# A change to a kernel

A Trainium2 kernel in raw Bass. Each change is traced through the code before it is run; then its result is given, and at the end why.

## The inputs

From the reference program:

~~~python
kernel_name = 'mk_seq_preln_d1_jaxref_r4_4c0f5b'
~~~

The reference program's inputs, by name, type and shape:

~~~text
L0_attn_x: float32 [2, 4096, 256]
L0_attn_Wq: float32 [256, 256]
L0_attn_Wk: float32 [256, 256]
L0_attn_Wv: float32 [256, 256]
L0_attn_Wo: float32 [256, 256]
L0_attn_Wf1: float32 [256, 16]
L0_attn_Wf2: float32 [16, 256]
L0_attn_Wg1: float32 [256, 16]
L0_attn_Wg2: float32 [16, 256]
L0_attn_norm_weight: float32 [256]
L0_ffn_w_q: float32 [256, 2048]
L0_ffn_bn_gamma: float32 [2048]
L0_ffn_bn_beta: float32 [2048]
L0_ffn_keys: float32 [8, 64, 2, 128]
L0_ffn_down_embed: float32 [4096, 256]
L0_ffn_up_embed: float32 [4096, 256]
~~~

## The kernel

This version passes the check below. Parts that the changes do not touch are left out, as marked.

~~~python
import concourse.bass as bass
from concourse import mybir
from contextlib import ExitStack
BATCH, SEQ, E = 2, 4096, 256
HEADS, D = 16, 16
P = 128
TOKENS = BATCH * SEQ
EG = E // P
TILE = 512
SUB = TILE // P
STEPS = SEQ // TILE
LN_EPS = 1e-5
FH, KD, TOPK, KEYS = 8, 128, 8, 64
QG = 2 * FH
QC = QG * KD
SIMS = QG * KEYS
EHI, ELO = 128, 32
CAND = 20
PAIRS = P // 2
NQ = 4
# ... lines 21 to 27 stand in the diff
SIM_STEPS = 14
ROUNDER = 1.5 * 2.0 ** 23
SMALLEST = 2.0 ** -100
SUBTILES = TOKENS // P
f32 = mybir.dt.float32
f16 = mybir.dt.float16
bf16 = mybir.dt.bfloat16
u32 = mybir.dt.uint32
ALU = mybir.AluOpType
ACT = mybir.ActivationFunctionType
AX = mybir.AxisListType
PP_STEPS = 13
QUAD = 32
# ... lines 41 to 44 left out
def inner(ap, n):
    if len(ap.shape) == 2:
        return ap.rearrange("p (a o) -> p a o", o=1).broadcast_to([ap.shape[0], ap.shape[1], n])
    return ap.rearrange("p a (b o) -> p a b o", o=1).broadcast_to([*ap.shape, n])
def pairs(eng, dst, a, b):
    eng.tensor_tensor(dst[:, :, 0:8], inner(a[:, :, 0], 8), b[:, :, 0:8], ALU.add)
    eng.tensor_tensor(dst[:, :, 8:12], inner(a[:, :, 1], 4), b[:, :, 0:4], ALU.add)
    for r in (2, 3):
        eng.tensor_tensor(dst[:, :, 8 + 2 * r:10 + 2 * r], inner(a[:, :, r], 2), b[:, :, 0:2], ALU.add)
    eng.tensor_tensor(dst[:, :, 16:20], a[:, :, 4:8], inner(b[:, :, 0], 4), ALU.add)
def attention(nc, x, wq, wk, wv, wo, wf1, wf2, wg1, wg2, norm_w, c_ident, c_sel, c_red, c_bm, down, x1_dram, x2t_dram,
# ... lines 56 to 59 left out
    with ExitStack() as ctx:
        def sb(name, shape, dt=f32):
            return ctx.enter_context(nc.sbuf_tensor(name, shape, dt))
        def ps(name, shape):
            return ctx.enter_context(nc.psum_tensor(name, shape, f32))
        def sem(name):
            return ctx.enter_context(nc.semaphore(name))
# ... lines 67 to 77 left out
        w_parts = [sb(f"w_parts{k}", [P, 2, EG, w.shape[2]], f16) for k, w in enumerate(w_all)]
# ... lines 79 to 97 left out
        xt = sb("xt", [P, 2, EG, TILE], f16)
# ... lines 99 to 121 left out
        x2t = sb("x2t", [P, SUB, 2 * EG, P], f16)
        pp = [ps(f"pp{i}", [P, TILE]) for i in range(2)]
        vb = [ps(f"vb{i}", [P, TILE]) for i in range(2)]
        o_ps = ps("o_ps", [P, TILE])
        fb = ps("fb", [P, TILE])
        pm = ps("pm", [P, EG, TILE])
# ... lines 128 to 174 left out
        def none_before(n):
            return isinstance(n, int) and n == 0
# ... lines 177 to 183 left out
        def _(sp):
# ... lines 185 to 207 left out
            def stack(n, b):
                if not (isinstance(n, int) and n < 2):
                    sp.wait_ge(s_vb, (n - 1) * UNITS)
                sp.wait_ge(s_vsplit, n + 1)
                for q in range(4):
                    for part in range(3):
                        sp.dma_start(v_s[b][part * QUAD:(part + 1) * QUAD, q],
                                     v_p[q * QUAD:(q + 1) * QUAD, part]).then_inc(s_vs, 16)
# ... lines 216 to 218 left out
            sp.dma_start(stage[:], down.rearrange("(p l) c -> p l c", l=ELO)).then_inc(s_down, 16)
# ... lines 220 to 298 left out
        def _(act):
            def evac(n, b, step, out, func, scale=1.0):
                act.wait_ge(s_ppfull, n * PP_STEPS + step + 1)
                nc.scalar.activation(out, pp[(b * PP_STEPS + step) % 2][0:out.shape[0], :], func,
# ... lines 303 to 319 left out
            def turned(n, b):
                for c in range(EG):
                    evac(n, b, c, xt[:, 0, c, :], ACT.Copy, XSCALE)
            def values(n, b):
# ... lines 324 to 326 left out
                for g in range(EG):
                    act.wait_ge(s_ppfull, n * PP_STEPS + 3 + g)
                    bank = pp[(b * PP_STEPS + 2 + g) % 2]
                    nc.scalar.activation(v_f[:, g, :], bank[:], ACT.Copy, scale=w_scl[:, 4:5])
                    nc.scalar.activation(v_p[:, 0, g, :], bank[:], ACT.Copy, scale=w_scl[:, 4:5]).then_inc(s_ppfree, 1)
                evac(n, b, 4, low[:], ACT.Copy, w_scl[0:48, 5:6])
            def second_part(n):
                for g in range(EG):
                    act.wait_ge(s_vr, n * EG + g + 1)
                    nc.scalar.activation(v_p[:, 1, g, :], v_r[:, g, :], ACT.Copy).then_inc(s_v2, 1)
# ... lines 337 to 345 left out
            def forget(n, b, g):
                if not (none_before(n) and g == 0):
                    act.wait_ge(s_scan, n * UNITS + g * D)
                nc.scalar.activation(fb[:], f_s[b][:, g, :], ACT.Copy).then_inc(s_fb, 1)
            def tail_sq(n, g):
                act.wait_ge(s_og, n * EG + g + 1)
                ts = slice(g * TILE, (g + 1) * TILE)
# ... lines 353 to 358 left out
            def tail_x2t(n):
                if not none_before(n):
                    act.wait_ge(s_x2st, n * 16)
                for c in range(EG):
                    act.wait_ge(s_x2tp, n * EG + c + 1)
                    i = nc.scalar.activation(x2t[:, :, c, :], pm[:, c, :].rearrange("p (s t) -> p s t", t=P), ACT.Copy,
# ... lines 365 to 396 left out
            for k, w in enumerate(w_all):
                nc.scalar.activation(w_parts[k][:, 0], w[:], ACT.Copy, scale=w_scl[:, k:k + 1]).then_inc(s_wh, 1)
# ... lines 399 to 417 left out
        def _(dve):
# ... lines 419 to 470 left out
            def tail_ogn(n, g):
                if g == 0:
                    dve.wait_ge(s_rms, n + 1)
                ts = slice(g * TILE, (g + 1) * TILE)
                nc.vector.tensor_tensor(og[:, ts], og[:, ts], sq[:, ts], ALU.mult).then_inc(s_ogn, 1)
            def tail_x1(n, half):
# ... lines 477 to 481 left out
                ss = slice(2 * half, 2 * half + 2)
                i = nc.vector.tensor_tensor(x1[:, ss, :].rearrange("p s e -> p (s e)"), pm[:, half, :],
                                            x_res[:, ss, :].rearrange("p s e -> p (s e)"), ALU.add)
# ... lines 485 to 580 left out
        def _(pe):
# ... lines 582 to 588 left out
            def pp_bank(n, b, step):
                if step >= 2 or not none_before(n):
                    pe.wait_ge(s_ppfree, n * PP_STEPS + step - 1)
                return pp[(b * PP_STEPS + step) % 2]
            def head(n, b, step, halves=(0, 1)):
                bank = pp_bank(n, b, step) if 0 in halves else pp[(b * PP_STEPS + step) % 2]
                if step < 2:
                    pe.wait_ge(s_xn, n + 1)
                    for s in range(SUB):
                        i = nc.tensor.transpose(bank[:, s * P:(s + 1) * P], xn[:, s, step * P:(step + 1) * P], ident[:])
                elif step < 9:
                    if step == 2 and 0 in halves:
# ... lines 601 to 603 left out
                    k = 0 if step < 4 else 1 if step == 4 else 2 if step < 7 else 3
                    g = step - (2, 4, 5, 7)[k]
                    cols = slice(0, 48) if step == 4 else slice(g * P, (g + 1) * P)
                    for c in halves:
                        for wpart, xpart in ((0, 0), (0, 1), (1, 0)):
                            i = nc.tensor.matmul(bank[0:cols.stop - cols.start, :], w_parts[k][:, wpart, c, cols],
                                                 xt[:, xpart, c, :], start=c == 0 and wpart == xpart,
                                                 stop=c == EG - 1 and wpart == 1)
                else:
                    if step == 9:
                        pe.wait_ge(s_ppfree, n * PP_STEPS + 5)
                    g = (step - 9) % EG
                    r = 0 if step < 11 else 32
# ... lines 617 to 690 left out
            for step in range(PP_STEPS):
                head(0, 0, step)
# ... lines 693 to 711 left out
def fold(nc, fw_q, gamma, beta, keys, up, c_route, cacc, stage, res):
    m_w, m_c, ones3, ident, down_t, up_s, iota, iotav, iotac, fold_f, sides, scl = res
    with ExitStack() as ctx:
        def sb(name, shape, dt=f32):
            return ctx.enter_context(nc.sbuf_tensor(name, shape, dt))
        def ps(name, shape):
            return ctx.enter_context(nc.psum_tensor(name, shape, f32))
        def sem(name):
            return ctx.enter_context(nc.semaphore(name))
        fq = sb("fq", [P, EG, QC])
        kn = sb("kn", [KEYS, FH, 2, KD])
        kt = sb("kt", [P, QG, KEYS])
        kts = sb("kts", [P, QG, KEYS])
        wt = sb("wt", [P, QG, E])
        yw = sb("yw", [P, 2, 2, E])
        gam = sb("gam", [P, QG])
        bet = sb("bet", [P, QG])
# ... lines 729 to 731 left out
        var = sb("var", [P, QG])
        mean = sb("mean", [P, QG])
        mh = sb("mh", [P, QG])
        s_bn = sb("s_bn", [P, QG])
        cst = sb("cst", [P, QG])
        cst3 = sb("cst3", [P, QG, 3])
        mf = sb("mf", [P, EG, SIMS])
        cf = sb("cf", [3, SIMS])
        cr = sb("cr", [3, SIMS])
        c1 = sb("c1", [3, SIMS], bf16)
        c2 = sb("c2", [3, SIMS], bf16)
        c3 = sb("c3", [3, SIMS], bf16)
        route = sb("route", [P, ROUTE])
# ... lines 745 to 748 left out
        bank = [ps(f"fb{i}", [P, 512]) for i in range(4)]
        ps_mx = ps("ps_mx", [P, 512])
# ... lines 751 to 773 left out
        NKEYT = QG // 8
        NWT = QG // 2
        NDT = EG * ELO // 4
        BY_ACT = NKEYT + NWT
        NUP = 4
        @block.sync
        def _(sp):
# ... lines 781 to 784 left out
            sp.dma_start(route[:], c_route).then_inc(s_ld, 16)
            sp.wait_ge(s_de, NDT)
            sp.dma_start(stage[:], up.rearrange("(p l) c -> p l c", l=ELO)).then_inc(s_up, 16)
# ... lines 788 to 794 left out
        def _(act):
            for j in range(NKEYT):
                act.wait_ge(s_pe, j + 1)
                nc.scalar.activation(kt[:, j * 8:j * 8 + 8, :].rearrange("p a b -> p (a b)"), bank[j % 2][:],
                                     ACT.Copy).then_inc(s_ea, 1)
            for j in range(NWT):
                act.wait_ge(s_pe, NKEYT + j + 1)
                nc.scalar.activation(wt[:, j * 2:j * 2 + 2, :].rearrange("p a b -> p (a b)"), bank[(NKEYT + j) % 2][:],
                                     ACT.Copy).then_inc(s_ea, 1)
            act.wait_ge(s_ds, 1)
            for j in range(NDT):
                act.wait_ge(s_de, j + 1)
                c, l4 = j % EG, j // EG
                nc.scalar.activation(down_t[:, 0, c, l4 * 4:l4 * 4 + 4, :].rearrange("p a b -> p (a b)"),
                                     bank[2 + j % 2][:], ACT.Copy, scale=scl[:, 0:1]).then_inc(s_dh, 1)
            for j in range(4):
                act.wait_ge(s_mm, j + 1)
                c, half = j % EG, j // EG
                nc.scalar.activation(mf[:, c, half * 512:(half + 1) * 512], bank[j][:], ACT.Copy).then_inc(s_mf, 1)
            act.wait_ge(s_us, 1)
            for j in range(NUP):
                if j == 1:
                    act.wait_ge(s_ms, 1)
                    nc.scalar.activation(m_w[:, 0], mf[:], ACT.Copy, scale=scl[:, 2:3]).then_inc(s_mh, 1)
                ls = slice(j * ELO // NUP, (j + 1) * ELO // NUP)
                nc.scalar.activation(up_s[:, 0, ls], stage[:, ls], ACT.Copy, scale=scl[:, 4:5]).then_inc(s_uh, 1)
        @block.tensor
        def _(pe):
            step = [0]
            def take(i):
                i.then_inc(s_pe, 1)
                step[0] += 1
            def free():
                if 2 <= step[0] < BY_ACT + 2:
                    pe.wait_ge(s_ea, step[0] - 1)
                elif step[0] >= 2:
                    pe.wait_ge(s_ev, step[0] - 1 - BY_ACT)
                return bank[step[0] % 2]
            def largest(k):
                pe.wait_ge(s_mx, k + 1)
                nc.tensor.transpose(ps_mx[0:1, 0:P], mx[:, 2:3], ident[:]).then_inc(s_mt, 1)
                pe.wait_ge(s_sc, k + 1)
                nc.tensor.matmul(ps_mx[:, 256:258], onesr[:], mx1[:, 2:4], start=True, stop=True).then_inc(s_bc, 1)
            largest(0)
            pe.wait_ge(s_ld, 16 * LOADS)
            for j in range(NKEYT):
                b = free()
                for i in range(8):
                    g = j * 8 + i
                    last = nc.tensor.transpose(b[:, i * KEYS:(i + 1) * KEYS], kn[:, g % FH, g // FH, :], ident[0:KEYS, 0:KEYS])
# ... lines 845 to 866 left out
            pe.wait_ge(s_ev, step[0] - BY_ACT)
# ... lines 868 to 882 left out
            for g in range(QG):
# ... lines 884 to 888 left out
            pe.wait_ge(s_ev, step[0] - BY_ACT)
            pe.wait_ge(s_dl, NDT)
            for j in range(4):
                c, half = j % EG, j // EG
                for i in range(8):
                    g = half * 8 + i
                    last = nc.tensor.matmul(bank[j][:, i * KEYS:(i + 1) * KEYS], wt[:, g, c * P:(c + 1) * P], kts[:, g, :],
                                            start=True, stop=True)
                last.then_inc(s_mm, 1)
            largest(1)
            for half in range(2):
                pe.wait_ge(s_mf, half + 1)
                for i in range(8):
                    g = half * 8 + i
                    last = nc.tensor.matmul(bank[half][0:3, i * KEYS:(i + 1) * KEYS], cst3[:, g, :], kt[:, g, :],
                                            start=True, stop=True)
                last.then_inc(s_mm, 1)
            largest(2)
        @block.vector
        def _(dve):
            step = [BY_ACT]
            def full():
                dve.wait_ge(s_pe, step[0] + 1)
                step[0] += 1
                return bank[(step[0] - 1) % 2]
            def magnitude(matrix):
                nc.vector.tensor_reduce(mx[:, 2:3], matrix, AX.X, ALU.max, apply_absolute_value=True).then_inc(s_mx, 1)
            def scale(k, turn):
                dve.wait_ge(s_mt, turn + 1)
# ... lines 918 to 920 left out
                dve.drain()
                nc.vector.tensor_scalar(e1[0:1, 0:1], mx1[0:1, 1:2].bitcast(u32), 0x7F800000, None, ALU.bitwise_and)
                dve.drain()
                nc.vector.tensor_scalar(mx1[0:1, 2:3].bitcast(u32), e1[0:1, 0:1], -1.0, float((2 * 127 + 13) << 23),
                                        ALU.mult, ALU.add)
                nc.vector.tensor_scalar(mx1[0:1, 3:4].bitcast(u32), e1[0:1, 0:1], float(13 << 23), None, ALU.subtract)
                dve.drain().then_inc(s_sc, 1)
                dve.wait_ge(s_bc, turn + 1)
                return nc.vector.tensor_copy(scl[:, 2 * k:2 * k + 2], ps_mx[:, 256:258])
            nc.vector.memset(onesr[:], 1.0)
            magnitude(stage[:].rearrange("p a b -> p (a b)"))
            scale(0, 0).then_inc(s_ds, 1)
            nc.vector.tensor_scalar(mcol[:], cacc[:, :, E], 1.0 / TOKENS, None, ALU.mult).then_inc(s_v, 1)
# ... lines 934 to 941 stand in the diff
            for j in range(NDT):
                dve.wait_ge(s_dh, j + 1)
                c, l4 = j % EG, j // EG
                nc.vector.scalar_tensor_tensor(down_t[:, 1, c, l4 * 4:l4 * 4 + 4, :].rearrange("p a b -> p (a b)"),
                                               bank[2 + j % 2][:], scl[:, 0:1],
                                               down_t[:, 0, c, l4 * 4:l4 * 4 + 4, :].rearrange("p a b -> p (a b)"),
                                               ALU.mult, ALU.subtract).then_inc(s_dl, 1)
            nc.vector.tensor_copy(cacc[:, 1, 0:P], full()[:, 0:P]).then_inc(s_ev, 1)
            nc.vector.tensor_copy(mrow[0:1, :], full()[0:1, 0:E]).then_inc(s_ev, 1)
            dve.drain()
            b = full()
            nc.vector.scalar_tensor_tensor(cc[:], cacc[:, :, 0:E], 1.0 / TOKENS,
                                           b[:, 0:EG * E].rearrange("p (c e) -> p c e", e=E),
# ... lines 955 to 965 left out
            nc.vector.tensor_copy(mean[:], full()[:, 0:QG]).then_inc(s_ev, 1)
# ... lines 967 to 970 left out
            nc.vector.tensor_tensor(kts[:], kt[:], inner(s_bn[:], KEYS), ALU.mult)
# ... lines 972 to 974 left out
            nc.vector.tensor_copy(cst3[:], inner(cst[:], 3))
# ... lines 976 to 986 left out
            nc.vector.tensor_scalar(cf[:], cf[:], scl[0:3, 2:3], XSCALE, ALU.mult, ALU.mult)
# ... lines 988 to 995 left out
            nc.vector.tensor_scalar(m_c[:], c1[:], ident[0:3, 0:1], None, ALU.mult)
            dve.drain()
            nc.vector.scalar_tensor_tensor(m_c[:], c2[:], ident[0:3, 1:2], m_c[:], ALU.mult, ALU.add)
            dve.drain()
            nc.vector.scalar_tensor_tensor(m_c[:], c3[:], ident[0:3, 2:3], m_c[:], ALU.mult, ALU.add)
            for j in range(NUP):
                if j == 1:
                    dve.wait_ge(s_mh, 1)
                    nc.vector.scalar_tensor_tensor(m_w[:, 1], mf[:], scl[:, 2:3], m_w[:, 0], ALU.mult, ALU.subtract)
                dve.wait_ge(s_uh, j + 1)
                ls = slice(j * ELO // NUP, (j + 1) * ELO // NUP)
                nc.vector.scalar_tensor_tensor(up_s[:, 1, ls], stage[:, ls], scl[:, 4:5], up_s[:, 0, ls],
                                               ALU.mult, ALU.subtract)
            nc.vector.tensor_scalar(scl[:, 6:7], scl[:, 1:2], 1.0 / XSCALE, None, ALU.mult)
            nc.vector.tensor_scalar(scl[:, 7:8], scl[:, 3:4], 1.0 / XSCALE, None, ALU.mult)
            nc.vector.tensor_scalar(scl[:, 8:9], scl[:, 0:1], GSCALE, None, ALU.mult)
            nc.vector.scalar_tensor_tensor(scl[:, 9:10], scl[:, 1:2], 1.0 / (GSCALE * PSCALE), scl[:, 5:6], ALU.mult, ALU.mult)
def experts(nc, x1_dram, x2t_dram, out, stage, res):
    m_w, m_c, ones3, ident, down_t, up_s, iota, iotav, iotac, fold_f, sides, scl = res
    x1_v = x1_dram.rearrange("(m p) e -> p m e", p=P)
    x2t_v = x2t_dram.rearrange("m p k t -> p m k t")
    with ExitStack() as ctx:
        def sb(name, shape, dt=f32):
            return ctx.enter_context(nc.sbuf_tensor(name, shape, dt))
        def ps(name, shape):
            return ctx.enter_context(nc.psum_tensor(name, shape, f32))
        def sem(name):
            return ctx.enter_context(nc.semaphore(name))
        xs = [sb(f"exs{i}", [P, 2, EG, P], f16) for i in range(2)]
        xt = [sb(f"ext{i}", [P, 2, EG, P], f16) for i in range(2)]
# ... lines 1026 to 1031 stand in the diff
        i8 = sb("i8", [P, QG, TOPK], u32)
        ix = sb("ix", [P, FH, TOPK])
        iy = sb("iy", [P, FH, TOPK])
        cand = sb("cand", [P, FH, CAND])
        code = sb("code", [P, FH, CAND])
        top = sb("top", [P, FH, TOPK])
        pos = sb("pos", [P, FH, TOPK], u32)
        posh = sb("posh", [P, FH, TOPK], f16)
        oh = sb("oh", [P, FH, TOPK, CAND], f16)
        ohc = sb("ohc", [P, FH, TOPK, CAND])
        ex = sb("ex", [P, FH, TOPK])
        rs = sb("rs", [P, FH])
        pf = sb("pf", [P, FH, TOPK])
        ecode = sb("ecode", [P, FH * TOPK])
# ... lines 1046 to 1068 stand in the diff
        s_oh = sem("e_oh")
        s_dec = sem("e_dec")
        s_ohc = sem("e_ohc")
        s_ec = sem("e_ec")
        s_pf = sem("e_pf")
        s_rt = sem("e_rt")
        s_rtp = sem("e_rtp")
        s_tr = sem("e_tr")
        s_rtt = sem("e_rtt")
        s_uh = sem("e_uh")
        s_oc = sem("e_oc")
        s_a = sem("e_a")
        s_g = sem("e_g")
        s_h = sem("e_h")
        s_gh = sem("e_gh")
        s_gp = sem("e_gp")
# ... lines 1085 to 1091 stand in the diff
        def later(it, i, k):
            return it + (i + k) // 2, (i + k) % 2
        def early(m):
            return isinstance(m, int) and m < 2
        def passes(eng, period):
            def body(it, first, left):
                for i in range(2):
                    period(it * 2 + i, it, i, first and i == 0, left - i)
            body(0, True, SUBTILES)
            with nc.Fori(1, SUBTILES // 2 - 2, engines=bass.OrderedEngineSet([eng.engine]), hint_back_edge=True) as it:
                body(it, False, SUBTILES)
            body(SUBTILES // 2 - 2, False, 4)
            body(SUBTILES // 2 - 1, False, 2)
        block = ctx.enter_context(nc.Block())
# ... lines 1106 to 1112 stand in the diff
                reach(sp, s_h, (m - 1) * AG)
                sp.dma_start(xt[i][:].rearrange("p a c t -> p (a c t)"),
                             x2t_v[:, bass.ds(m, 1), :, :].rearrange("p m k t -> p (m k t)")).then_inc(s_xt[i], 16)
            def load_x1(m, i):
                reach(sp, s_y, m - 1)
                sp.dma_start(x1[i][:], x1_v[:, bass.ds(m, 1), :].rearrange("p m e -> p (m e)")).then_inc(s_x1[i], 16)
            def store(m, i):
                sp.wait_ge(s_y, m + 1)
                sp.dma_start(out[bass.ts(m, P), :], y[i][:]).then_inc(s_st, 16)
            load_xs(0, 0)
            load_xs(1, 1)
            load_xt(0, 0)
            load_xt(1, 1)
            load_xs(2, 0)
            load_xs(3, 1)
            def period(m, it, i, first, left):
                if left > 2:
                    load_xt(m + 2, i)
                if left > 4:
# ... lines 1132 to 1136 left out
            store(SUBTILES - 2, 0)
            store(SUBTILES - 1, 1)
            sp.wait_ge(s_st, 16 * SUBTILES)
        @block.gpsimd
        def _(pool):
            def decode(m):
                pool.wait_ge(s_simu, m + 1)
                nc.gpsimd.tensor_tensor(held_p[:], held_q[:], held_q[:], ALU.mult)
                nc.gpsimd.tensor_scalar(ix[:], i8[:, 0:FH, :], float(KEYS), None, ALU.mult)
                nc.gpsimd.tensor_copy(iy[:], i8[:, FH:QG, :])
# ... lines 1147 to 1149 left out
            def lookup(m, half):
                if half == 0:
                    pool.wait_ge(s_oh, m + 1)
                    reach(pool, s_ec, m)
                hs = slice(half * FH // 2, (half + 1) * FH // 2)
                nc.gpsimd.tensor_tensor(ohc[:, hs], oh[:, hs], code[:, hs].rearrange("p h (o c) -> p h o c", o=1).broadcast_to(
                    [P, FH // 2, TOPK, CAND]), ALU.mult).then_inc(s_ohc, 1)
            def routed(m):
                pool.wait_ge(s_ec, m + 1)
                pool.wait_ge(s_pf, m + 1)
                reach(pool, s_rtp, m)
                nc.gpsimd.tensor_tensor(held_p[:], held_q[:], held_q[:], ALU.mult)
                nc.gpsimd.tensor_copy(rt[:, 2], pf[:].rearrange("p h k -> p (h k)"))
                nc.gpsimd.tensor_scalar(eh[:], ecode[:], 1.0 / ELO, None, ALU.mult)
                pool.drain()
                nc.gpsimd.tensor_tensor(rt[:, 3], pf[:].rearrange("p h k -> p (h k)"), rt[:, 2], ALU.subtract)
                nc.gpsimd.tensor_scalar(eh[:], eh[:], -(ELO - 1) / (2.0 * ELO), ROUNDER, ALU.add, ALU.add)
# ... lines 1167 to 1170 left out
                nc.gpsimd.tensor_scalar(el[:], eh[:], float(ELO), None, ALU.mult)
                pool.drain()
                nc.gpsimd.tensor_tensor(rt[:, 1], ecode[:], el[:], ALU.subtract).then_inc(s_rt, 1)
            def low(m, i, j, left):
                pool.wait_ge(s_gp, m * AG + j + 1)
                if left > 1 or j < 4:
                    if j % 2:
                        pool.wait_ge(s_oc, NQ * m + j // 2 + 3)
                    else:
                        pool.wait_ge(s_uh, NQ * m + j // 2 + 3)
                ts = slice(j * 16, (j + 1) * 16)
                nc.gpsimd.tensor_tensor(gp[i][:, 1, :, ts], gh[i][:, j], gp[i][:, 0, :, ts], ALU.subtract).then_inc(s_gl, 1)
# ... lines 1183 to 1190 left out
            def period(m, it, i, first, left):
                if left > 2:
                    lookup(m + 2, 0)
                low(m, i, 0, left)
                if left > 2:
                    lookup(m + 2, 1)
                low(m, i, 1, left)
                if left > 2:
                    routed(m + 2)
                low(m, i, 2, left)
                low(m, i, 3, left)
                if left > 3:
                    decode(m + 3)
                for j in range(4, AG):
                    low(m, i, j, left)
            passes(pool, period)
        @block.scalar
        def _(act):
            def softmax_exp(m):
                act.wait_ge(s_top, m + 1)
                nc.scalar.activation(ex[:], ex[:], ACT.Exp, scale=scl[:, 7:8]).then_inc(s_exp, 1)
            def pad(m):
                act.wait_ge(s_rt, m + 1)
                reach(act, s_tr, m)
# ... lines 1215 to 1226 stand in the diff
                    reach(act, s_gl, (m - 1) * AG)
                nc.scalar.activation(gh[i][:, :, 4 * j:4 * j + 4, :].rearrange("p k l t -> p l k t"),
                                     ps_h[j % 2][:].rearrange("p l (k t) -> p l k t", t=16),
                                     ACT.Gelu_apprx_tanh, scale=scl[:, 6:7]).then_inc(s_gh, 1)
            def high(m, i, j):
                act.wait_ge(s_g, m * AG + j + 1)
                if j == 0:
# ... lines 1234 to 1247 stand in the diff
                for j in range(AG):
# ... lines 1249 to 1255 stand in the diff
                    if left > 3 and j == 5:
                        softmax_exp(m + 3)
                    if left > 2 and j == 7:
                        pad(m + 2)
            passes(act, period)
        @block.tensor
        def _(pe):
            def sims(m, it, i, lo, hi):
                if lo == hi:
# ... lines 1265 to 1287 stand in the diff
                if j == 0:
                    pe.wait_ge(s_xt[i], it * 16 + 16)
                reach(pe, s_gh, m * AG + j - 1)
                for k in range(4):
                    out_k, l = ps_h[j % 2][:, k, :], 4 * j + k
                    for c in range(EG):
                        nc.tensor.matmul(out_k, down_t[:, 0, c, l, :], xt[i][:, 0, c, :], start=c == 0, stop=False)
                        nc.tensor.matmul(out_k, down_t[:, 0, c, l, :], xt[i][:, 1, c, :], start=False, stop=False)
# ... lines 1296 to 1312 stand in the diff
                    pe.wait_ge(s_gl, m * AG + AG)
                    reach(pe, s_y, m)
                for l in range(4 * j, 4 * j + 4):
                    nc.tensor.matmul(ps_o[:, 0:E], gp[i][:, 0, l, :], up_s[:, 0, l, :], start=l == 0, stop=False)
                    nc.tensor.matmul(ps_o[:, 0:E], gp[i][:, 0, l, :], up_s[:, 1, l, :], start=False, stop=False)
                    last = nc.tensor.matmul(ps_o[:, 0:E], gp[i][:, 1, l, :], up_s[:, 0, l, :], start=False, stop=l == ELO - 1)
                if j == AG - 1:
                    last.then_inc(s_o, 1)
            sims(0, 0, 0, 0, SIM_STEPS)
# ... lines 1322 to 1328 stand in the diff
                if not early(m):
                    combine(m - 2, i, AG - 1)
# ... lines 1331 to 1337 stand in the diff
                        hidden(m + 1, *later(it, i, 1), j)
# ... lines 1339 to 1363 stand in the diff
                for h in range(FH):
                    nc.vector.max(top[:, h, :], cand[:, h, :])
                dve.drain()
                nc.vector.tensor_tensor(ex[:], top[:], inner(top[:, :, 0], TOPK), ALU.subtract).then_inc(s_top, 1)
            def places(m):
                for h in range(FH):
                    nc.vector.max_index(pos[:, h, :], top[:, h, :], cand[:, h, :])
            def marks(m):
                dve.drain()
                nc.vector.tensor_copy(posh[:], pos[:])
                dve.drain()
                reach(dve, s_ohc, 2 * m)
                nc.vector.tensor_tensor(oh[:], inner(posh[:], CAND),
                                        iotac[:].rearrange("p (o a c) -> p o a c", o=1, a=1).broadcast_to([P, FH, TOPK, CAND]),
                                        ALU.is_equal).then_inc(s_oh, 1)
            def normal(m):
# ... lines 1380 to 1384 left out
                reach(dve, s_rt, m)
                nc.vector.scalar_tensor_tensor(pf[:], ex[:], PSCALE, inner(rs[:], TOPK), ALU.mult, ALU.mult).then_inc(s_pf, 1)
            def experts_of(m):
                dve.wait_ge(s_ohc, 2 * m + 2)
                reach(dve, s_rt, m)
                nc.vector.tensor_reduce(ecode[:].rearrange("p (h k) -> p h k", k=TOPK), ohc[:], AX.X, ALU.add).then_inc(s_ec, 1)
            def whole(table):
                n = table.shape[1]
                return table[:].rearrange("p (o b d) -> p o b d", o=1, d=DUP).broadcast_to([P, CP, n // DUP, DUP])
            def along(c, row, n):
                return rtt[c][:, row].rearrange("p b (o d) -> p b o d", o=1).broadcast_to([P, CP, n // DUP, DUP])
            def split(ap):
                return ap.rearrange("p b (n d) -> p b n d", d=DUP)
            def high_hot(m, c):
                dve.wait_ge(s_rtt, NQ * m + c + 1)
# ... lines 1400 to 1414 stand in the diff
                dve.wait_ge(s_x1[i], it * 16 + 16)
# ... lines 1416 to 1424 stand in the diff
                normal(m)
                marks(m)
                if m < 2:
                    experts_of(m)
            high_hot(0, 0)
            low_hot(0, 0)
            high_hot(0, 1)
            low_hot(0, 1)
            def period(m, it, i, first, left):
                gate(m, i, 0)
# ... lines 1435 to 1456 stand in the diff
                    best(m + 3)
                if left > 1:
                    high_hot(m + 1, 0)
                gate(m, i, 5)
                if left > 3:
                    places(m + 3)
                if left > 1:
                    low_hot(m + 1, 0)
                gate(m, i, 6)
                if left > 3:
                    normal(m + 3)
                    marks(m + 3)
                if left > 1:
                    high_hot(m + 1, 1)
                gate(m, i, 7)
                if left > 1:
                    low_hot(m + 1, 1)
            passes(dve, period)
            finish(SUBTILES - 2, SUBTILES // 2 - 1, 0)
            finish(SUBTILES - 1, SUBTILES // 2 - 1, 1)
def build(nc, x, wq, wk, wv, wo, wf1, wf2, wg1, wg2, norm_w, fw_q, gamma, beta, keys, down, up,
          c_ident, c_sel, c_red, c_bm, c_route, out):
    x1_dram = nc.dram_tensor("x1_dram", (TOKENS, E), f32, kind="Internal").ap()
    x2t_dram = nc.dram_tensor("x2t_dram", (SUBTILES, P, 2 * EG, P), f16, kind="Internal").ap()
    with ExitStack() as ctx:
        cacc = ctx.enter_context(nc.sbuf_tensor("cacc", [P, EG, E + 1], f32))
        ident = ctx.enter_context(nc.sbuf_tensor("ident", [P, P], f32))
        stage = ctx.enter_context(nc.sbuf_tensor("stage", [P, ELO, E], f32))
        attention(nc, x, wq, wk, wv, wo, wf1, wf2, wg1, wg2, norm_w, c_ident, c_sel, c_red, c_bm, down, x1_dram, x2t_dram,
                  cacc, ident, stage)
        def sb(name, shape, dt=f32):
            return ctx.enter_context(nc.sbuf_tensor(name, shape, dt))
        res = (
            sb("m_w", [P, 2, EG, SIMS], f16),
            sb("m_c", [3, SIMS], bf16),
            sb("ones3", [3, P], bf16),
            ident,
# ... lines 1494 to 1500 stand in the diff
            sb("scl", [P, 10]),
        )
        fold(nc, fw_q, gamma, beta, keys, up, c_route, cacc, stage, res)
        experts(nc, x1_dram, x2t_dram, out.rearrange("b t e -> (b t) e"), stage, res)
INPUTS = ["L0_attn_x", "L0_attn_Wq", "L0_attn_Wk", "L0_attn_Wv", "L0_attn_Wo", "L0_attn_Wf1", "L0_attn_Wf2", "L0_attn_Wg1",
          "L0_attn_Wg2", "L0_attn_norm_weight", "L0_ffn_w_q", "L0_ffn_bn_gamma", "L0_ffn_bn_beta", "L0_ffn_keys",
          "L0_ffn_down_embed", "L0_ffn_up_embed"]
def constants():
    import numpy as np
    k, m = np.arange(P)[:, None, None], np.arange(P)[None, None, :]
    dv = np.arange(D)[None, :, None]
    row, i = np.arange(3 * QUAD)[:, None, None] % QUAD, np.arange(4)[None, :, None]
    sel = (row // 4 == m // D) & (row % 4 == i)
    red = (k // D == m // D) & (m % D == dv)
    bm = np.arange(P)[:, None] // D == np.arange(P)[None, :] // D
# ... lines 1516 to 1523 stand in the diff
    f = np.float32
    return {
        "c_ident": np.eye(P, dtype=f),
        "c_sel": sel.reshape(3 * QUAD, -1).astype(f),
        "c_red": red.reshape(P, -1).astype(f) * f(D ** -0.5),
        "c_bm": bm.astype(f) * f(1.0 / D),
        "c_route": route.astype(f),
    }
def kernel(**inputs):
    import numpy as np
    import concourse.bacc as bacc
    from concourse.bass_utils import run_bass_kernel_spmd
    nc = bacc.Bacc("TRN2", target_bir_lowering=False, num_devices=1)
    arrays = {f"in_{n}": np.ascontiguousarray(inputs[n]) for n in INPUTS} | constants()
    wv = arrays["in_L0_attn_Wv"].reshape(E, EG, HEADS // EG, 4, 4).transpose(0, 1, 3, 2, 4)
    arrays["in_L0_attn_Wv"] = np.ascontiguousarray(wv.reshape(E, E))
# ... lines 1540 to 1544 left out
~~~

## The check

Each version is built for the chip and then run in the instruction-level simulator with its race detector on. The run must end, and the outputs must be finite and agree with the reference within bounds. A version can fail by a data race, a semaphore race, a deadlock, NaN or inf, wrong values, a read of memory that it has not written, or a refusal by the build. The simulator fills memory that was never written with NaN and refuses most reads of bytes that still belong to an earlier tile.

## Change 1, to the kernel above

~~~diff
--- before.py
+++ after.py
@@ -21,7 +21,7 @@
 CP = PAIRS // NQ
 DUP = 16
 AG = P // 16
-ROUTE = EHI + 2 * ELO + PAIRS + 2 + CAND
+ROUTE = EHI + ELO + PAIRS + 2 + CAND
 XSCALE = 1024.0
 PSCALE = 16384.0
 GSCALE = 2.0 ** -24
@@ -934,8 +934,8 @@
             dve.wait_ge(s_ld, 16 * LOADS)
             nc.vector.memset(ones3[:], 1.0)
             nc.vector.tensor_copy(iota[:], route[:, 0:EHI])
-            nc.vector.tensor_copy(iotav[:], route[:, EHI:EHI + 2 * ELO])
-            nc.vector.tensor_copy(fold_f[:], route[:, EHI + 2 * ELO:EHI + 2 * ELO + PAIRS])
+            nc.vector.tensor_copy(iotav[:], route[:, EHI:EHI + ELO])
+            nc.vector.tensor_copy(fold_f[:], route[:, EHI + ELO:EHI + ELO + PAIRS])
             nc.vector.tensor_copy(sides[:], route[:, ROUTE - CAND - 2:ROUTE - CAND])
             nc.vector.tensor_copy(iotac[:], route[:, ROUTE - CAND:ROUTE])
             dve.drain()
@@ -1026,6 +1026,7 @@
         x1 = [sb(f"ex1{i}", [P, E]) for i in range(2)]
         y = [sb(f"ey{i}", [P, E]) for i in range(2)]
         held = sb("held", [P, 1])
+        held_i = sb("held_i", [P, 1])
         held_p = sb("held_p", [P, 1])
         held_q = sb("held_q", [P, 1])
         s8 = sb("s8", [P, QG, TOPK])
@@ -1046,23 +1047,26 @@
         eh = sb("eh", [P, FH * TOPK])
         el = sb("el", [P, FH * TOPK])
         rt = sb("rt", [P, 4, FH * TOPK], f16)
+        ss = [sb(f"ss{i}", [P, SIMS]) for i in range(2)]
+        rtf = sb("rtf", [P, 4, PAIRS], f16)
         rtp = sb("rtp", [P, 4, 2, FH * TOPK], f16)
         rtt = [sb(f"rtt{c}", [P, 4, CP, DUP], f16) for c in range(NQ)]
         uh = [sb(f"uh{c}", [P, CP, EHI], f16) for c in range(NQ)]
-        vl = [sb(f"vl{c}", [P, 2, CP, 2 * ELO], f16) for c in range(NQ)]
+        vl = [sb(f"vl{c}", [P, 2, CP, ELO], f16) for c in range(NQ)]
         gp = [sb(f"gp{i}", [P, 2, ELO, P], f16) for i in range(2)]
         gh = [stage[:].rearrange("p (i l) (b t) -> p i (l b) t", i=2, t=P)[:, i].rearrange(
             "p (k l) (b t) -> p k (l b) t", k=AG, t=16) for i in range(2)]
-        ps_s = ps("ps_s", [P, SIMS])
+        ps_s = ps("ps_s", [P, 512])
         ps_h = [ps(f"ps_h{i}", [P, 4, P]) for i in range(2)]
-        ps_a = [ps(f"ps_a{i}", [P, 2, 8, ELO]) for i in range(2)]
-        ps_t = ps("ps_t", [P, 512])
+        ps_a = [ps(f"ps_a{i}", [P, 2, 8, ELO]) for i in range(4)]
         ps_o = ps("ps_o", [P, 512])
         s_xs = [sem(f"e_xs{i}") for i in range(2)]
         s_xt = [sem(f"e_xt{i}") for i in range(2)]
         s_x1 = [sem(f"e_x1{i}") for i in range(2)]
         s_st = sem("e_st")
-        s_sim = sem("e_sim")
+        s_simh = sem("e_simh")
+        s_ss = sem("e_ss")
+        s_rtf = sem("e_rtf")
         s_simu = sem("e_simu")
         s_top = sem("e_top")
         s_exp = sem("e_exp")
@@ -1085,7 +1089,7 @@
         s_gl = sem("e_gl")
         s_o = sem("e_o")
         s_y = sem("e_y")
-        SIM_AT = (0, 0, 0, 0, 0, 0, 5, 10, SIM_STEPS)
+        SIM_AT = (0, 4, 7, 7, 7, 7, 11, 14, SIM_STEPS)
         def reach(eng, sem_, n):
             if not (isinstance(n, int) and n <= 0):
                 eng.wait_ge(sem_, n)
@@ -1106,7 +1110,7 @@
         @block.sync
         def _(sp):
             def load_xs(m, i):
-                reach(sp, s_sim, m - 1)
+                reach(sp, s_simh, 2 * m - 2)
                 sp.dma_start(xs[i][:].rearrange("p a c t -> p (a c t)"),
                              x2t_v[:, bass.ds(m, 1), :, :].rearrange("p m k t -> p (m k t)")).then_inc(s_xs[i], 16)
             def load_xt(m, i):
@@ -1215,12 +1219,17 @@
                 for b in range(2):
                     last = nc.scalar.activation(rtp[:, :, b, :], rt[:], ACT.Copy, scale=sides[:, b:b + 1])
                 last.then_inc(s_rtp, 1)
+            def similar(m, i, side):
+                act.wait_ge(s_simh, 2 * m + side + 1)
+                reach(act, s_simu, m - 1)
+                nc.scalar.activation(ss[i][:, side * 512:(side + 1) * 512], ps_s[:], ACT.Copy).then_inc(s_ss, 1)
+            def folded(m):
+                act.wait_ge(s_tr, m + 1)
+                nc.scalar.activation(rtf[:].rearrange("p a b -> p (a b)"), ps_s[:, 0:4 * PAIRS], ACT.Copy).then_inc(s_rtf, 1)
             def turned(m, c):
-                if c == 0:
-                    act.wait_ge(s_tr, m + 1)
+                act.wait_ge(s_rtf, m + 1)
                 reach(act, s_oc, NQ * (m - 1) + c + 1)
-                part = ps_t[:, 0:4 * PAIRS].rearrange("p (a b) -> p a b", a=4)[:, :, c * CP:(c + 1) * CP]
-                nc.scalar.activation(rtt[c][:], inner(part, DUP), ACT.Copy).then_inc(s_rtt, 1)
+                nc.scalar.activation(rtt[c][:], inner(rtf[:, :, c * CP:(c + 1) * CP], DUP), ACT.Copy).then_inc(s_rtt, 1)
             def gelu(m, i, j):
                 act.wait_ge(s_h, m * AG + j + 1)
                 if j == 0:
@@ -1234,14 +1243,23 @@
                     reach(act, s_o, m - 1)
                 ts = slice(j * 16, (j + 1) * 16)
                 nc.scalar.activation(gp[i][:, 0, :, ts], gh[i][:, j], ACT.Copy).then_inc(s_gp, 1)
+            for side in range(2):
+                similar(0, 0, side)
             for j in range(AG):
                 gelu(0, 0, j)
+            for side in range(2):
+                similar(1, 1, side)
             softmax_exp(0)
             pad(0)
+            folded(0)
+            for side in range(2):
+                similar(2, 0, side)
             softmax_exp(1)
             turned(0, 0)
             turned(0, 1)
             turned(0, 2)
+            for side in range(2):
+                similar(3, 1, side)
             pad(1)
             softmax_exp(2)
             def period(m, it, i, first, left):
@@ -1249,7 +1267,11 @@
                     high(m, i, j)
                     if j == 1:
                         turned(m, 3)
+                    if left > 4 and j in (2, 7):
+                        similar(m + 4, i, j // 7)
                     if left > 1:
+                        if j == 3:
+                            folded(m + 1)
                         if j in (3, 5, 7):
                             turned(m + 1, j // 2 - 1)
                         gelu(m + 1, 1 - i, j)
@@ -1265,23 +1287,26 @@
                     return
                 if lo == 0:
                     pe.wait_ge(s_xs[i], it * 16 + 16)
-                    reach(pe, s_simu, m)
+                    reach(pe, s_ss, 2 * m)
                 for step in range(lo, hi):
+                    if step == 7:
+                        reach(pe, s_rtf, m - 2)
+                        pe.wait_ge(s_ss, 2 * m + 1)
                     side, k = step // 7, step % 7
                     cols = slice(side * 512, (side + 1) * 512)
                     if k == 0:
-                        last = nc.tensor.matmul(ps_s[:, cols], ones3[:], m_c[:, cols], start=True, stop=False)
+                        last = nc.tensor.matmul(ps_s[:], ones3[:], m_c[:, cols], start=True, stop=False)
                     else:
                         c, (xpart, wpart) = (k - 1) // 3, ((0, 0), (0, 1), (1, 0))[(k - 1) % 3]
-                        last = nc.tensor.matmul(ps_s[:, cols], xs[i][:, xpart, c, :], m_w[:, wpart, c, cols], start=False,
+                        last = nc.tensor.matmul(ps_s[:], xs[i][:, xpart, c, :], m_w[:, wpart, c, cols], start=False,
                                                 stop=k == 6)
-                if hi == SIM_STEPS:
-                    last.then_inc(s_sim, 1)
-            def turn(m):
+                    if k == 6:
+                        last.then_inc(s_simh, 1)
+            def turn(m, taken):
                 pe.wait_ge(s_rtp, m + 1)
-                reach(pe, s_rtt, NQ * m)
+                pe.wait_ge(s_ss, taken)
                 for q in range(4):
-                    last = nc.tensor.matmul(ps_t[:, q * PAIRS:(q + 1) * PAIRS], rtp[:, q].rearrange("p b k -> p (b k)"), fold_f[:],
+                    last = nc.tensor.matmul(ps_s[:, q * PAIRS:(q + 1) * PAIRS], rtp[:, q].rearrange("p b k -> p (b k)"), fold_f[:],
                                             start=True, stop=True)
                 last.then_inc(s_tr, 1)
             def hidden(m, it, i, j):
@@ -1296,17 +1321,27 @@
                         last = nc.tensor.matmul(out_k, down_t[:, 1, c, l, :], xt[i][:, 0, c, :], start=False,
                                                 stop=c == EG - 1)
                 last.then_inc(s_h, 1)
+            def gate_row(j, n, b, part):
+                c, p = j // 2, j % 2 * 8 + n
+                rows = slice(b * FH * TOPK, (b + 1) * FH * TOPK)
+                return nc.tensor.matmul(ps_a[j % 4][:, b, n, :], uh[c][rows, p, :], vl[c][rows, part, p, :], start=part == 0,
+                                        stop=part == 1)
             def weights(m, j):
-                c = j // 2
                 if j % 2 == 0:
-                    pe.wait_ge(s_oc, NQ * m + c + 1)
-                reach(pe, s_g, m * AG + j - 1)
+                    pe.wait_ge(s_oc, NQ * m + j // 2 + 1)
+                reach(pe, s_g, m * AG + j - 3)
+                before = j > 0 or not (isinstance(m, int) and m == 0)
                 for n in range(8):
-                    p = (j % 2) * 8 + n
-                    to = ps_a[j % 2][:, :, n, :]
                     for part in range(2):
-                        last = nc.tensor.matmul(to, uh[c][:, p, :], vl[c][:, part, p, :].rearrange("p (b l) -> p b l", l=ELO),
-                                                start=part == 0, stop=part == 1)
+                        gate_row(j, n, 0, part)
+                        if before:
+                            last = gate_row((j - 1) % AG, n, 1, part)
+                if before:
+                    last.then_inc(s_a, 1)
+            def weights_end():
+                for n in range(8):
+                    for part in range(2):
+                        last = gate_row(AG - 1, n, 1, part)
                 last.then_inc(s_a, 1)
             def combine(m, i, j):
                 if j == 0:
@@ -1322,7 +1357,8 @@
             for j in range(AG):
                 hidden(0, 0, 0, j)
             sims(1, 0, 1, 0, SIM_STEPS)
-            turn(0)
+            turn(0, 4)
+            pe.wait_ge(s_rtf, 1)
             sims(2, 1, 0, 0, SIM_STEPS)
             sims(3, 1, 1, 0, SIM_STEPS)
             def period(m, it, i, first, left):
@@ -1331,7 +1367,7 @@
                 for j in range(AG):
                     weights(m, j)
                     if left > 1 and j == 3:
-                        turn(m + 1)
+                        turn(m + 1, 2 * m + 9 if left > 4 else 2 * SUBTILES)
                     if left > 4:
                         sims(m + 4, *later(it, i, 4), SIM_AT[j], SIM_AT[j + 1])
                     if left > 1:
@@ -1339,25 +1375,26 @@
                     if j and not first:
                         combine(m - 1, 1 - i, j - 1)
             passes(pe, period)
+            weights_end()
             combine(SUBTILES - 2, 0, AG - 1)
             for j in range(AG):
                 combine(SUBTILES - 1, 1, j)
         @block.vector
         def _(dve):
-            def largest(m):
-                dve.wait_ge(s_sim, m + 1)
+            def largest(m, i):
+                dve.wait_ge(s_ss, 2 * m + 2)
                 nc.vector.memset(held[:], 0.0)
                 for g in range(QG):
-                    nc.vector.max(s8[:, g, :], ps_s[:, g * KEYS:(g + 1) * KEYS])
+                    nc.vector.max(s8[:, g, :], ss[i][:, g * KEYS:(g + 1) * KEYS])
             def sums(m):
                 dve.drain()
                 pairs(nc.vector, cand, s8[:, 0:FH, :], s8[:, FH:QG, :])
-            def indices(m, lo, hi):
+            def indices(m, i, lo, hi):
                 if lo == 0:
                     reach(dve, s_dec, m)
-                    nc.vector.memset(held[:], 0.0)
+                    nc.vector.memset(held_i[:], 0.0)
                 for g in range(lo, hi):
-                    last = nc.vector.max_index(i8[:, g, :], s8[:, g, :], ps_s[:, g * KEYS:(g + 1) * KEYS])
+                    last = nc.vector.max_index(i8[:, g, :], s8[:, g, :], ss[i][:, g * KEYS:(g + 1) * KEYS])
                 if hi == QG:
                     last.then_inc(s_simu, 1)
             def best(m):
@@ -1400,15 +1437,15 @@
                 reach(dve, s_a, (m - 1) * AG + 2 * c + 2)
                 nc.vector.tensor_tensor(split(uh[c][:]), whole(iota), along(c, 0, EHI), ALU.is_equal).then_inc(s_uh, 1)
             def low_hot(m, c):
-                nc.vector.tensor_tensor(split(vl[c][:, 1]), whole(iotav), along(c, 1, 2 * ELO), ALU.is_equal)
-                dve.drain()
-                nc.vector.tensor_tensor(split(vl[c][:, 0]), split(vl[c][:, 1]), along(c, 2, 2 * ELO), ALU.mult)
-                nc.vector.tensor_tensor(split(vl[c][:, 1]), split(vl[c][:, 1]), along(c, 3, 2 * ELO), ALU.mult).then_inc(s_oc, 1)
+                nc.vector.tensor_tensor(split(vl[c][:, 1]), whole(iotav), along(c, 1, ELO), ALU.is_equal)
+                dve.drain()
+                nc.vector.tensor_tensor(split(vl[c][:, 0]), split(vl[c][:, 1]), along(c, 2, ELO), ALU.mult)
+                nc.vector.tensor_tensor(split(vl[c][:, 1]), split(vl[c][:, 1]), along(c, 3, ELO), ALU.mult).then_inc(s_oc, 1)
             def gate(m, i, j):
                 dve.wait_ge(s_a, m * AG + j + 1)
                 if j == 0:
                     dve.wait_ge(s_gh, m * AG + AG)
-                nc.vector.scalar_tensor_tensor(gh[i][:, j], ps_a[j % 2][:].rearrange("p b n l -> p l (b n)"), scl[:, 8:9],
+                nc.vector.scalar_tensor_tensor(gh[i][:, j], ps_a[j % 4][:].rearrange("p b n l -> p l (b n)"), scl[:, 8:9],
                                                gh[i][:, j], ALU.mult, ALU.mult).then_inc(s_g, 1)
             def finish(m, it, i):
                 dve.wait_ge(s_o, m + 1)
@@ -1416,9 +1453,9 @@
                 reach(dve, s_st, m * 16)
                 nc.vector.scalar_tensor_tensor(y[i][:], ps_o[:, 0:E], scl[:, 9:10], x1[i][:], ALU.mult, ALU.add).then_inc(s_y, 1)
             for m in range(3):
-                largest(m)
+                largest(m, m % 2)
                 sums(m)
-                indices(m, 0, QG)
+                indices(m, m % 2, 0, QG)
                 dve.drain()
                 best(m)
                 places(m)
@@ -1435,22 +1472,22 @@
                 if not early(m):
                     finish(m - 2, *later(it, i, -2))
                 if left > 3:
-                    largest(m + 3)
+                    largest(m + 3, 1 - i)
                 high_hot(m, 2)
                 gate(m, i, 1)
                 if left > 3:
                     sums(m + 3)
-                    indices(m + 3, 0, 8)
+                    indices(m + 3, 1 - i, 0, 8)
                 low_hot(m, 2)
                 gate(m, i, 2)
                 if left > 2:
                     experts_of(m + 2)
                 if left > 3:
-                    indices(m + 3, 8, 11)
+                    indices(m + 3, 1 - i, 8, 11)
                 high_hot(m, 3)
                 gate(m, i, 3)
                 if left > 3:
-                    indices(m + 3, 11, QG)
+                    indices(m + 3, 1 - i, 11, QG)
                 low_hot(m, 3)
                 gate(m, i, 4)
                 if left > 3:
@@ -1494,7 +1531,7 @@
             sb("down_t", [P, 2, EG, ELO, EHI], f16),
             sb("up_s", [P, 2, ELO, E], f16),
             sb("iota", [P, EHI], f16),
-            sb("iotav", [P, 2 * ELO], f16),
+            sb("iotav", [P, ELO], f16),
             sb("iotac", [P, CAND], f16),
             sb("fold_f", [P, PAIRS], f16),
             sb("sides", [P, 2]),
@@ -1516,8 +1553,8 @@
     tok, second = np.arange(P), np.arange(P) % 16 // 8
     route = np.zeros((P, ROUTE))
     route[:, 0:EHI] = np.arange(EHI)
-    route[:, EHI:EHI + 2 * ELO] = np.arange(2 * ELO) - ELO * (tok[:, None] >= FH * TOPK)
-    route[:, EHI + 2 * ELO:EHI + 2 * ELO + PAIRS] = (tok // 16 * 8 + tok % 8)[:, None] == np.arange(PAIRS)
+    route[:, EHI:EHI + ELO] = np.arange(ELO)
+    route[:, EHI + ELO:EHI + ELO + PAIRS] = (tok // 16 * 8 + tok % 8)[:, None] == np.arange(PAIRS)
     route[:, ROUTE - CAND - 2] = second == 0
     route[:, ROUTE - CAND - 1] = second == 1
     route[:, ROUTE - CAND:] = np.arange(CAND)
~~~

### Trace

1. Hunks in order.
   - `ROUTE` shrinks by 32, and `iotav`/`fold_f` read moved columns of `route`.
   - `held_i`, `ss` (2 × 4096 B) and `rtf` (512 B) are added, and `vl` is halved.
   - PSUM: `ps_s` takes one bank, `ps_a` four, and `ps_t` is gone.
   - `s_sim` becomes `s_simh`, `s_ss` and `s_rtf`; `SIM_AT` changes.
   - SP: `load_xs` waits on `s_simh`.
   - ACT: `similar` and `folded` are new, `turned` reads `rtf`, and prologue and period calls are added.
   - PE: `sims` waits per side, `turn` writes `ps_s`, and `gate_row`, `weights` and `weights_end` split each gate group over two row halves.
   - DVE: `largest`/`indices` read `ss`, `low_hot` uses width `ELO`, and `gate` reads `ps_a[j % 4]`.
   - Host: the `route` constants change.

2. Space. PSUM: `ps_s` 512 fp32 is 1 bank, `ps_h` 2, `ps_a` 4 (2·8·32·4 = 2048 B each), `ps_o` 1, so 8 of 8. SBUF in the experts phase: outer tensors and `res` come to 2056+512+32768+8192+2048+256+32768+32768+256+64+40+128+8+40 = 111904 B. The phase's own tensors come to 96432 B, with `gp` 32768, `uh` 16384, and `rtt`, `vl`, `ss` 8192 each. The total is 208336 B against about 212,800, so about 4,500 B remain; small-tensor padding does not use that up. The net growth is about 450 B.

3. Route layout. 128+32+64+2+20 = 246 columns. The host writes `np.arange(ELO)` at 128:160 and the fold matrix at 160:224, and the copies use the same slices. Formerly the 64-wide `iotav` masked one half per row. Now `rows = slice(b * FH * TOPK, ...)` selects rows 0:64 or 64:128, giving the same products. `whole(iotav)` yields [P,16,2,16], matching `along(c, 1, ELO)`, and the output layout `[:, b, n, :]` is unchanged for `gate`.

4. Does `s_a` still mean a finished group? `weights(0,0)` increments nothing, and `weights(0,1)` finishes gate 0 with count 1. `weights(m,j)` brings the count to 8m+j, after b=1 of group j-1. `gate(m,j)` waits 8m+j+1, supplied by `weights(m,j+1)`; `gate(m,7)` gets it from `weights(m+1,0)`, and for m=63 from `weights_end` (512). `high_hot(m,c)` waits `(m - 1) * AG + 2 * c + 2`, so both halves of `uh[c]` have been read, including the late read in `weights(m,0)` of c=3.

5. Bank reuse in `ps_a`. `reach(pe, s_g, m * AG + j - 3)` proves gate j-4 done before bank j%4 is rewritten. While DVE reads bank j, PE writes j+1 and later up to j+3. No DVE/PE meeting remains.

6. Do `start` flags disturb interleaved groups? Order for one n: (j,b0,part0), (j-1,b1,part0), (j,b0,part1), (j-1,b1,part1). The two chains are in different banks, and the PSUM page makes the clear per bank. Each pair ends before the next n starts in its bank.

7. Different row tiles in one bank is the sharper question. The PSUM page warns about it. Within a call the two tiles hit different banks. Tile 64 reaches bank j only in the next call. `hidden` or `combine`, full-array matmuls, lie between calls, except at m=63, j=0→1. There `gate_row(0,7,0,1)` is followed by (7,7,b1), (1,0,b0), then (0,0,b1) in bank 0. The (1,0,b0) matmul shares row tile 0 with the first, and the TensorE page has matmuls start and end in program order. Tile 64's write therefore starts after the earlier stream has passed; drain overlap is a small residual doubt.

8. `ps_s` in a middle period, m=10 (item 14). PE j=0: `reach(pe, s_ss, 2 * m)` is 28, so item 13's sides are both copied. j=1 ends step 6 and `s_simh` becomes 29. ACT j=2 copies side 0, making `s_ss` 29. PE j=3: `turn(11, 29)` waits exactly that before overwriting. ACT j=3 `folded(11)` makes `s_rtf` 12. PE j=5, step 7: `reach(pe, s_rtf, m - 2)` is 12 and `s_ss` ≥ 29. j=6 makes `s_simh` 30, and ACT j=7 copies side 1. All handovers are ordered.

9. Does that cycle block? ACT's j=2 copy follows `high(10,2)`, needing gate 2, needing `weights(10,3)`, which PE issues before `turn`. The j=7 copy needs gate 7, hence `weights(11,0)`, issued before `sims(15)` waits for 30. `folded` follows `high(10,3)`, needing `weights(10,4)`, after `turn` but before the step 7 wait. `hidden(11,3)` needs only `gelu(11,1)`. `combine(10,0)` at period 11, j=1 needs `s_gl` 88 and `finish(9)`, which follows `gate(11,0)`, fed by `weights(11,1)` just issued. `weights(m,2)` needs `low_hot(m,1)`, after `gate(m-1,7)`, fed by `weights(m,0)`. No cycle.

10. Prologue. `sims(0)` step 7 waits `s_ss` 1, and ACT's first call is `similar(0,0,0)`. `sims(1)` wants 2 then 3, and `turn(0,4)` wants 4. ACT then runs `softmax_exp(0)`, `pad(0)`, `folded(0)`, and PE's `wait_ge(s_rtf, 1)` opens `sims(2)`. `similar(2)` needs `s_simu` 1 and `similar(3)` needs 2; DVE reaches these before its `normal(1)` and `normal(2)` waits. `largest(2)` needs 6, met before `similar(3)`. The Pool prologue is not printed, but its waits are unchanged.

11. Tail. For m=60..62 `turn` waits 128, which `similar(63,1)` in period 59 reaches. Does `turn(62)` overwrite `ps_s` before `folded(61)`? `weights(61,0)` needed `s_oc`, hence `turned(61,0)`, which waited `s_rtf` 62. That closes it. `combine(63,0)` wants `s_y` 63 from `finish(62)`, after `combine(62,7)`.

12. Other buffers. `ss[i]` is rewritten after `reach(act, s_simu, m - 1)`, i.e. `indices(m-2)` done; parity `1 - i` for m+3 is right. `rtf` is rewritten at j=3 behind `high(m,3)`, whose wait for `gate(m,3)` follows `high_hot(m,3)`'s wait for `turned(m,3)`. `load_xs` at 2m-2 means items through m-2 are consumed. `rtf` as f16 holds values already f16, folded one to one, so it is exact. ACT and DVE may read PSUM; Pool gains no PSUM operand.

13. Weighing. No certain fault appears. The riskiest new access is the row-half write into a bank the other half used, held apart by PE order and the two-bank stagger. The riskiest shared buffer is `ps_s` under `turn`, closed by `pe.wait_ge(s_ss, taken)` and the `s_rtf` wait at step 7. The forecast is a pass, with a bank conflict between row tiles as the main alternative.

Verdict before the run: it passes the check (chance of passing: 84 in 100).

### Result

The version failed with a data race.

~~~text
PsumBankConflict: PSUM bank conflict (core 0): PE WRITE(ps_a0) and the earlier PE WRITE(ps_a0) both use PSUM bank 3, partitions 0-31, and nothing orders them: the earlier instruction is PE instruction #2809 and engine PE is only synchronized with PE instructions through #2793. PSUM collision: two Tensor Engine matmuls from different row tiles (stationary operands at SBUF partitions 0 and 64, tiling mode 64x128) write the same PSUM bank quadrant (partitions 0-127 and 0-127) without ordering. The PE array runs different row tiles of one tiling mode concurrently; on trn2 this is NRT error 1004 (PSUM_COLLISION) at 4 or more fp32 columns per matmul and silently wrong sums at 1-2 columns.
Prior Instruction I-7441 :  PE Matmult out=[dt.float32@ps_a0_set+224:[[512, 128], [1, 32]]] in=[dt.float16@vl0_set+736:[[1024, 64], [1, 32]], dt.float16@uh0_set+896:[[2048, 64], [1, 128]]] start_tensor_calc=False stop_tensor_calc=True tile_size=(64, 128) tile_position=(0, 0) 
Current Instruction I-7475 :  PE Matmult out=[dt.float32@ps_a0_set+256:[[512, 128], [1, 32]]] in=[dt.float16@vl0_set+65536:[[1024, 64], [1, 32]], dt.float16@uh0_set+131072:[[2048, 64], [1, 128]]] start_tensor_calc=True stop_tensor_calc=False tile_size=(64, 128) tile_position=(64, 0) 
~~~

## Trying a fix

Step 7 of the trace named this conflict. In `ps_a0`, offset 224 is row tile 0's `gate_row(0, 7, 0, 1)` and offset 256 is row tile 64's `gate_row(0, 0, 1, 0)`. PE's synchronization stops at #2793, before #2809, so queue order needs a completion wait.

~~~diff
--- before.py
+++ after.py
@@ -1090,4 +1090,5 @@
         s_o = sem("e_o")
         s_y = sem("e_y")
+        s_a0 = sem("e_a0")
         SIM_AT = (0, 4, 7, 7, 7, 7, 11, 14, SIM_STEPS)
         def reach(eng, sem_, n):
@@ -1332,7 +1333,11 @@
                 reach(pe, s_g, m * AG + j - 3)
                 before = j > 0 or not (isinstance(m, int) and m == 0)
+                if before:
+                    pe.wait_ge(s_a0, m * AG + j)
                 for n in range(8):
                     for part in range(2):
-                        gate_row(j, n, 0, part)
+                        lower = gate_row(j, n, 0, part)
+                        if n == 7 and part == 1:
+                            lower.then_inc(s_a0, 1)
                         if before:
                             last = gate_row((j - 1) % AG, n, 1, part)
@@ -1340,4 +1345,5 @@
                     last.then_inc(s_a, 1)
             def weights_end():
+                pe.wait_ge(s_a0, AG * SUBTILES)
                 for n in range(8):
                     for part in range(2):
~~~

Each `weights` call adds one to `s_a0` at its last row-tile-0 matmul, so `m * AG + j` counts exactly the earlier calls, and 512 serves `weights_end`. Row tile 64 then enters a bank after tile 0 has finished there. The reverse turn is covered by `s_g`, whose gate waited on `s_a`. The wait needs only earlier PE work, so no deadlock arises. One semaphore is added; a fault hidden in the `ps_s` handovers is the remaining risk. Chance of passing: 86 in 100.

The patched version passed the check.

The run confirms the `s_a0` order in the simulator with its race detector on; the patched version was not run on a chip. The patch cures the fault. The wait is wider than the conflict: it stands at the head of `weights`, so it also holds the next group's b=0 matmuls, which go to another bank. The two halves inside a call stay interleaved, and `weights_end` has its own wait.

## Why change 1 failed

The deciding rule is in the PSUM page of the Trainium skill: different row tiles may not write one bank quadrant at the same time, and software has to order them. Before the change, `uh[c][:, p, :]` used all 128 rows, so the gate matmuls were not split into row tiles.

Each matmul has 32 columns, which is in the error 1004 range. For the named pair, likely at m=0, the `sims` and `hidden` matmuls lie between, so physical overlap is doubtful. At m=63, j=0 to 1, only two gate matmuls do. Whether a chip collides is unclear.

The trace in hindsight. Step 7 found the right place and closed it wrongly. From "matmuls start and end in program order" it concluded that tile 64's write "starts after the earlier stream has passed". In-order start and end do not mean that one ends before the next starts: the TensorE page shows row tiles starting about 4 ns apart while all are in flight. The PSUM page asks for synchronization by software. Matmuls issued in between and a stagger over two banks are no such synchronization.

The printed code showed it beforehand. `gate_row` sends b=0 and b=1 to the same `ps_a[j % 4]`, and `weights` waits on `s_oc` and on `s_g` for gate j-4. Neither waits for gate j-1's first half. PE does not wait on `s_a` itself, and the wait on `s_g` carries only `s_a` counts from older gates. Step 7's "small residual doubt" about drain overlap pointed at this missing order, but step 7 confined it to m=63, j=0→1, while other bank handovers from b=0 to b=1 lacked the wait too. Step 13 kept the conflict as the main alternative at too low a weight, calling the write "held apart by PE order and the two-bank stagger".

To carry over. When matmuls of different row tiles of one tiling mode write the same quadrant of one PSUM bank, as after a split into row halves, look for a semaphore wait (direct or through another engine) or an explicit drain that proves that the earlier tile's writes have completed before the other tile's first write. PE issue order, or matmuls in between, do not count as that ordering.
